# A change to a kernel

A Trainium2 kernel in raw Bass. Each change is traced through the code before it is run; then its result is given, and at the end why.

## The inputs

From the reference program:

~~~python
kernel_name = 'mk_metaformer_d2_conv_nchw128_r2_36a2cf'
~~~

The reference program's inputs, by name, type and shape:

~~~text
x: float32 [4, 64, 128, 128]
L0_conv_s_ll: float32 [64]
L0_conv_s_lh: float32 [64]
L0_conv_s_hl: float32 [64]
L0_conv_s_hh: float32 [64]
L0_conv_w1: float32 [64, 256]
L0_conv_b1: float32 [64]
L0_conv_w2: float32 [256, 64]
L0_conv_b2: float32 [256]
L0_ffn_gate_w: float32 [32, 64]
L0_ffn_gate_b: float32 [32]
L0_ffn_weight1: float32 [32, 65, 256]
L0_ffn_weight2: float32 [32, 257, 64]
L1_conv_w_ud: float32 [64, 64, 9]
L1_conv_w_du: float32 [64, 64, 9]
L1_conv_w_lr: float32 [64, 64, 9]
L1_conv_w_rl: float32 [64, 64, 9]
L1_ffn_router_w: float32 [64, 8]
L1_ffn_router_b: float32 [8]
L1_ffn_expert_w: float32 [8, 64, 64]
L1_ffn_expert_b: float32 [8, 64]
~~~

## The kernel

This version passes the check below. Parts that the changes do not touch are left out, as marked.

~~~python
import numpy as np
import concourse.bass as bass
from concourse import mybir
from contextlib import ExitStack
F32 = mybir.dt.float32
F32R = mybir.dt.float32r
BF16 = mybir.dt.bfloat16
U32 = mybir.dt.uint32
ACT = mybir.ActivationFunctionType
ALU = mybir.AluOpType
AXX = mybir.AxisListType.X
P = 128
B, C, H, W = 4, 64, 128, 128
HP, WP = H // 2, W // 2
JR = 4
N = JR * W
NG = HP // JR
CHUNKS = NG * B
SLOT = B * HP * WP
TOK = HP * W
E0, HID, K0 = 32, 256, 8
XBUFS = 10
E1 = 8
TAPS = 9
ND = 5
PAD = 8
# ... lines 27 to 32 left out
def wait(engine, sem, count):
    if not isinstance(count, int) or count > 0:
        engine.wait_ge(sem, count)
def settle(engine, sem):
    engine.sem_inc(sem, 1)
def pipelined(engine, step, total, unroll, lag, tail=0, head=1):
# ... lines 39 to 49 left out
class Chain:
    def __init__(self, engine, sem, base=0, count=0):
        self.engine, self.sem, self.base, self.count = engine, sem, base, count
    def __call__(self, instruction):
        self.count += 1
        instruction.then_inc(self.sem, 1)
        self.engine.wait_ge(self.sem, self.base + self.count)
def bcast(ap, axis, count):
    out = ap.unsqueeze(axis)
    shape = list(out.shape)
    shape[axis] = count
    return out.to_broadcast(shape)
class Mem:
    def __init__(self, nc, ctx, phase):
# ... lines 64 to 69 stand in the diff
        return self.ctx.enter_context(self.nc.semaphore(f"{self.phase}_{name}"))
    def sems(self, name, n):
        return [self.sem(f"{name}{i}") for i in range(n)]
MIX_LOADS = 2 + 12 + 1 + 2
def load_mixture(sp, g, a):
    def load(dst, src):
        sp.dma_start(dst, src, allow_slow_non_contiguous=True).then_inc(g.mix_loaded, 16)
# ... lines 77 to 82 left out
class Views:
    def __init__(self, tensor, at):
        self.tensor, self.at = tensor, at
    def take(self, *shape, parts=P):
        n = int(np.prod(shape))
        v = self.tensor[0:parts, self.at:self.at + n]
        self.at += n
        assert self.at <= self.tensor.shape[1]
        if len(shape) == 1:
            return v
        names = "abcde"[:len(shape)]
        sizes = {c: s for c, s in zip(names, shape)}
        return v.rearrange(f"p ({' '.join(names)}) -> p {' '.join(names)}", **sizes)
def setup_block0(nc, g, a):
    with ExitStack() as ctx:
# ... lines 98 to 110 left out
        loaded, ident_ready, const_ready = m.sem("loaded"), m.sem("ident"), m.sem("const")
        turned, gate_blocks, gate_centred = m.sem("turned"), m.sem("gblk"), m.sem("gcen")
        rec_ready, rec_turned, exp_ready, chain, done = (
            m.sem("rec"), m.sem("recT"), m.sem("es"), m.sem("chain"), m.sem("done"))
        g.setup_sems = [loaded, ident_ready, const_ready, turned, gate_blocks, gate_centred, rec_ready, rec_turned,
                        exp_ready, chain, done]
        NL = 2 * 8 + 1 + 4 + 1
        with nc.Block() as block:
            @block.sync
            def _(sp):
                def load(dst, src):
                    sp.dma_start(dst, src, allow_slow_non_contiguous=True).then_inc(loaded, 16)
                for h in range(2):
                    part = slice(h * C, h * C + C)
                    load(w1n[:, :, h], a["w1"].rearrange("o (j c) -> o j c", j=4))
                    load(gwn[:, h], a["gate_w"])
                    load(w2n[part, :, 0:C], a["w2"].rearrange("(j c) o -> c j o", j=4))
                    load(w2n[part, :, C:C + 1], a["b2"].rearrange("(j c o) -> c j o", j=4, o=1))
                    for j, s in enumerate(("s_ll", "s_lh", "s_hl", "s_hh")):
                        load(s4[part, j:j + 1], a[s].rearrange("(c o) -> c o", o=1))
                load(g.b1[0:C], a["b1"].rearrange("(c o) -> c o", o=1))
                for q in range(4):
                    load(g.gate_b[q * E0:q * E0 + E0, :], a["gate_b"].rearrange("(e o) -> e o", o=1))
                load(g.w2bias, a["weight2"][:, HID:HID + 1, :].rearrange("e h o -> e (h o)"))
                sp.wait_ge(loaded, 16 * NL)
            @block.gpsimd
            def _(pool):
                pool.memset(g.ident, 0.0).then_inc(ident_ready, 1)
                pool.wait_ge(ident_ready, 1)
                pool.affine_select(out=g.ident, in_=g.ident, compare_op=ALU.not_equal, fill=1.0,
                                   base=0, pattern=[[-1, P]], channel_multiplier=1).then_inc(ident_ready, 1)
            @block.vector
            def _(dve):
# ... lines 144 to 170 left out
                dve.tensor_tensor(g.Cm[:], g.ident, g.J[:], ALU.subtract).then_inc(const_ready, 1)
                dve.wait_ge(loaded, 16 * NL)
# ... lines 173 to 178 left out
                dve.wait_ge(turned, 1)
# ... lines 180 to 200 left out
            def _(act):
                act.wait_ge(loaded, 16 * NL)
                act.activation(es[:], s4[:], ACT.Exp).then_inc(exp_ready, 1)
            @block.tensor
            def _(pe):
                pe.wait_ge(ident_ready, 2)
                pe.wait_ge(loaded, 16 * NL)
                for j in range(4):
                    pe.transpose(psT[:, j * C:j * C + C], w1n[:, j].rearrange("o h c -> o (h c)"), g.ident[0:C, 0:C])
                pe.transpose(psG[:, 0:E0], gwn[:].rearrange("e h c -> e (h c)"), g.ident[0:E0, 0:E0]).then_inc(turned, 1)
                pe.wait_ge(rec_ready, 1)
                for v in range(2):
                    last = pe.transpose(psB[:, v * P:v * P + P], bcomb[:, v].rearrange("p r c -> p (r c)"), g.ident)
                last.then_inc(rec_turned, 1)
                pe.wait_ge(const_ready, 1)
                pe.wait_ge(gate_blocks, 1)
                pe.matmul(psG[:, 256:256 + 2 * E0], g.Cm[:], gtb[:], start=True, stop=True,
                          ).then_inc(gate_centred, 1)
def wavelet_mixer(nc, g, a):
    AHEAD = 3
    LAG = 5
    PAIRS = CHUNKS // 2
    with ExitStack() as ctx:
        m = Mem(nc, ctx, "wm")
        xc = [m.ps("xc0"), m.ps("xc1")]
# ... lines 226 to 243 left out
        with nc.Block() as block:
# ... lines 245 to 285 left out
            def _(pe):
# ... lines 287 to 318 left out
                def token_centre(c):
                    wait(pe, s["x1"], c + 1)
                    wait(pe, s["tsquared"], c)
                    pe.matmul(tc[:], g.Cm[:], buf(c), start=True, stop=True).then_inc(s["tcentred"], 1)
# ... lines 323 to 350 left out
            def _(act):
                load_ln_exp(nc, act)
                def square(c):
                    wait(act, s["centred"], c + 1)
                    wait(act, s["parts"], c - 1)
                    act.activation(sq[c % 2], xc[c % 2][:], ACT.Square).then_inc(s["squared"], 1)
                def log_of_variance(c):
                    wait(act, s["var"], c + 1)
                    wait(act, s["normed"], c - 1)
# ... lines 360 to 363 left out
                def copy_low(c):
                    wait(act, s["low"], c + 1)
                    wait(act, s["rec"], c - 1)
                    act.activation(lowS[c % 2], tv[:, 0:N // 2], ACT.Identity, bias=g.b1[:]).then_inc(s["low_s"], 1)
# ... lines 368 to 391 left out
            def _(pool):
                def low_of_square(c):
                    wait(pool, s["high"], c + 1)
                    pool.tensor_tensor(sq_lo[:], sq[c % 2], sq_hi[:].bitcast(F32), ALU.subtract).then_inc(s["parts"], 1)
                def low_of_x(c):
                    wait(pool, s["xhigh"], c + 1)
                    wait(pool, s["centred"], c - 1)
                    pool.tensor_tensor(xl[c % 2][:], buf(c), xh[c % 2][:].bitcast(F32), ALU.subtract
                                       ).then_inc(s["xparts"], 1)
                for c in range(2):
                    low_of_x(c)
                for c in steps:
                    if now(c):
                        low_of_square(c)
                    if now(c + 2):
                        low_of_x(c + 2)
            @block.vector
            def _(dve):
                dve.tensor_copy(Cmr[:], g.Cm[:]).then_inc(exact_ready, 1)
# ... lines 411 to 425 left out
                def normalise(c):
                    wait(dve, s["rstd"], c + 1)
                    wait(dve, s["low"], c - 1)
                    dve.tensor_tensor(nn[c % 2], xc[c % 2][:], rr[c % 2], ALU.mult).then_inc(s["normed"], 1)
# ... lines 430 to 433 left out
                def scale_logits(pair):
# ... lines 435 to 437 left out
                    at = p * (TOK + PAD) + k * N
                    dve.tensor_tensor(g.E[:, at:at + N], lg[:], trs, ALU.mult).then_inc(s["glog"], 1)
                def block_top(pair):
                    k, p = divmod(pair, B // 2)
                    at = p * (TOK + PAD) + k * N
# ... lines 443 to 446 left out
                for c in range(CHUNKS + LAG + 1):
# ... lines 448 to 455 left out
                    if c >= 7 and c % 2 == 1:
                        block_top((c - 7) // 2)
                    if now(c - 1):
# ... lines 459 to 464 stand in the diff
        v.take(P), v.take(2 * E0), v.take(E0, B), v.take(1), v.take(K0), v.take(2))
    g.small_at = v.at
# ... lines 467 to 473 stand in the diff
        ex = Views(g.X, 0).take(2 * TOK + PAD)
        v = Views(g.X, g.small_at)
        gath, xcg = v.take(2, K0, C), v.take(2, K0, C)
        sqg = gath
        mx, own, oth = v.take(2, 8), v.take(2, 17), v.take(2, 17)
        mg, nb, zt, rz = v.take(2), v.take(2), v.take(2), v.take(2)
# ... lines 480 to 484 left out
        mean, var, pooled = v.take(2, K0), v.take(2, K0), v.take(2, C)
        hT = v.take(2, E0 * B)
        hid = g.W1[:, 0:ROUNDS, :]
        idx = m.sb("idx", [P, 2, K0], U32)
        jdx = m.sb("jdx", [P, 2, K0], U32)
# ... lines 490 to 495 stand in the diff
            m.sem(n) for n in ("chain", "swr", "sw", "nb", "exp", "pk", "sw2", "rows", "gath"))
        indexed, vln, vexp, pooled_r, poolT, pT_r, hid_r, hT_r, out_r, oT_r, outT_r, done = (
            m.sem(n) for n in ("mi", "vln", "vexp", "pool", "poolT", "pT", "hid", "hT", "out", "oT", "outT", "dn"))
        hid_s, hid_t, removed, padded_r, shared, mixed = g.setup_sems[2:8]
        pair_of = [g.E[:, 0:TOK], g.E[:, TOK + PAD:2 * TOK + PAD]]
        rest_of = [g.E[:, 0:TOK + PAD], g.E[:, TOK:2 * TOK + PAD]]
        data_of = [ex[:, 0:TOK], ex[:, TOK + PAD:2 * TOK + PAD]]
        padded = [ex[:, 0:TOK + PAD], ex[:, TOK:2 * TOK + PAD]]
# ... lines 504 to 509 stand in the diff
            def _(dve):
                link = Chain(dve, chain)
                dve.memset(pT[C:C + 1], 1.0).then_inc(padded_r, 1)
                for p in range(2):
                    last = dve.max(out=mx[:, p], in_=g.cand[:, p])
# ... lines 515 to 520 left out
                dve.tensor_scalar(nb, nb, g.gate_b[:], None, ALU.add).then_inc(biased, 1)
                for p in range(2):
# ... lines 523 to 526 left out
                    dve.tensor_scalar(rows[:, p], own[:, p, K0:2 * K0], 2.0, base[:, p:p + 1],
                                      ALU.mult, ALU.add).then_inc(rows_ready, 1)
# ... lines 529 to 531 left out
                dve.tensor_scalar(own[:, :, K0:2 * K0], jf, hpc, None, ALU.add).then_inc(packed, 1)
# ... lines 533 to 535 left out
                shape = [P, 2, K0, K0]
# ... lines 537 to 554 left out
                dve.wait_ge(gathered, 16 * 2 * K0)
# ... lines 556 to 570 left out
                dve.tensor_tensor(pair_of[0][:, SHARE:TOK], data_of[0][:, SHARE:TOK], pair_of[0][:, SHARE:TOK],
                                  ALU.subtract).then_inc(done, 1)
                dve.tensor_tensor(pair_of[1], data_of[1], pair_of[1], ALU.subtract).then_inc(done, 1)
                dve.wait_ge(done, 2)
            @block.scalar
            def _(act):
                load_ln_exp(nc, act)
                act.wait_ge(biased, 1)
                for p in range(2):
                    act.activation(own[:, p, 0:K0], mx[:, p], ACT.Exp, bias=nb[:, p:p + 1]).then_inc(exped, 1)
# ... lines 581 to 586 stand in the diff
                act.activation(var, var, ACT.Exp, scale=-0.5).then_inc(vexp, 1)
                act.activation(warm[:], g.eps[:, 0:1], ACT.Gelu)
                act.wait_ge(padded_r, 3)
                act.wait_ge(poolT, 1)
                act.activation(pT[0:C, :, 0:B], psp[0:C, 0:P].rearrange("p (b e) -> p e b", b=B), ACT.Copy
                               ).then_inc(pT_r, 1)
                for r in range(0, ROUNDS, 2):
                    act.wait_ge(hid_r, r + 2)
                    act.activation(hid[:, r:r + 2], psh[:, r * HID:(r + 2) * HID].rearrange("p (r n) -> p r n", r=2),
                                   ACT.Copy).then_inc(hid_s, 1)
                turned = psh[:].rearrange("p (r t j x) -> p t r j x", r=ROUNDS, t=2, j=GROUPS)
# ... lines 598 to 603 left out
                src = psp[0:C, 256:256 + E0 * B].rearrange("p (e a b) -> p a b e", e=E0, a=2)
# ... lines 605 to 615 left out
                act.wait_ge(mixed, 1)
            @block.gpsimd
            def _(pool):
# ... lines 619 to 624 stand in the diff
                        pool.indirect_dma_start(
                            out=gath[:, p, i, :], out_offset=None,
# ... lines 627 to 633 stand in the diff
                pool.wait_ge(shared, 1)
            @block.tensor
# ... lines 636 to 641 stand in the diff
                pe.wait_ge(pooled_r, 1)
                for p in range(2):
                    last = pe.matmul(psp[0:C, p * 2 * E0:(p + 1) * 2 * E0], pooled[:, p], sel64,
# ... lines 645 to 654 left out
                for r in range(ROUNDS):
                    pe.wait_ge(hid_s, r // 2 + 1)
                    for t in range(2):
                        at = r * HID + t * P
# ... lines 659 to 674 left out
def apply_and_first_scan(nc, g, a):
    BEHIND = 11
    LINES = 128
    PAIRS = CHUNKS // 2
    STEPS = (LINES + BEHIND + 3) // 4
    SWITCH = CHUNKS // 2
    with ExitStack() as ctx:
        m = Mem(nc, ctx, "af")
# ... lines 683 to 689 stand in the diff
        s.update(zip(("hi", "full", "lo", "conv"), g.scan_sems[0][:4]))
        s.update(zip(("high", "parts"), g.setup_sems[0:2]))
        Xv = g.X[:].rearrange("p (s n) -> p s n", s=2)
        Xl = g.X[:].rearrange("p (s b j w) -> p s b j w", s=2, b=B, j=HP)
# ... lines 694 to 699 stand in the diff
            return (sq_late if n >= SWITCH else sq_early)[n % 2]
        def buf(n):
            return (late if n >= SWITCH else early)[n % B]
# ... lines 703 to 707 left out
        with nc.Block() as block:
            @block.sync
            def _(sp):
                def load(n):
# ... lines 712 to 719 stand in the diff
                    if n + 2 < CHUNKS:
# ... lines 721 to 726 stand in the diff
            def _(pe):
                def convolve(n):
                    out = ps[n % 2][:, 0:B * 64].rearrange("p (b w) -> p b w", b=B)
                    pe.wait_ge(s["hi"], n)
                    for t in (g.Tlo[0], g.Thi[0]):
# ... lines 732 to 734 left out
                    pe.wait_ge(s["lo"], n)
# ... lines 736 to 739 left out
                def delta(n):
                    k, p = divmod(n // 2, 2)
                    at = p * (TOK + PAD) + k * N
# ... lines 743 to 747 left out
                    last.then_inc(s["delta"], 2)
                def centre(n):
                    wait(pe, s["x2"], n + 1)
                    wait(pe, s["normed"], n - 1)
                    src = buf(n).rearrange("p (q v) -> p v q", v=2)
                    for h, v in ((0, 0), (1, 1), (0, 1), (1, 0)):
                        rows = slice(h * C, h * C + C)
# ... lines 755 to 757 left out
                def variance(n):
                    wait(pe, s["parts"], n + 1)
                    wait(pe, s["high"], n + 1)
                    wait(pe, s["lnv"], n)
                    wait(pe, s["x2"], min(n // 2 * 2 + (4 if n % 2 else 2), CHUNKS))
                    pe.matmul(vv[:], Jr[:], sq_hi[n % 2][:], start=True, stop=False)
                    pe.matmul(vv[:], Jr[:], sq_lo[:], start=False, stop=True).then_inc(s["var"], 1)
                for t in range(STEPS):
                    for i in range(4):
# ... lines 767 to 769 left out
                        if i == 0 and t < PAIRS:
                            delta(2 * t)
                        if i == 1 and t < PAIRS:
                            centre(2 * t)
                        if i == 2 and 1 <= t <= PAIRS:
                            variance(2 * t - 1)
# ... lines 776 to 781 stand in the diff
                def square(n):
                    wait(act, s["centred"], n + 1)
                    wait(act, s["normed"], n - 1)
                    act.activation(halves(sq(n)), xc[n % 2], ACT.Square).then_inc(s["squared"], 1)
                    wait(act, s["var"], n - 1)
                    act.activation(halves(sq_hi[n % 2][:]), xc[n % 2], ACT.Square).then_inc(s["high"], 1)
                def rstd(n):
                    wait(act, s["var"], n + 1)
                    act.activation(sq(n), vv[:], ACT.Ln, bias=g.eps[:, 0:1]).then_inc(s["lnv"], 1)
                    act.wait_ge(s["lnv"], n + 1)
                    act.activation(sq(n), sq(n), ACT.Exp, scale=-0.5).then_inc(s["rstd"], 1)
                for t in range(PAIRS + 1):
                    if t < PAIRS:
                        square(2 * t)
                    if t >= 1:
                        rstd(2 * t - 1)
                    if t < PAIRS:
                        rstd(2 * t)
# ... lines 800 to 805 stand in the diff
                    wait(pool, s["var"], n)
                    pool.tensor_tensor(sq_lo[:], sq(n), sq_hi[n % 2][:].bitcast(F32), ALU.subtract
                                       ).then_inc(s["parts"], 1)
            @block.vector
            def _(dve):
                def split(x, n):
                    wait(dve, s["full"], n)
                    dve.wait_ge(s["hi"], n + 1)
                    dve.tensor_tensor(g.yl[:, :, inner], x, g.yh[:, :, inner].bitcast(F32), ALU.subtract
                                      ).then_inc(s["lo"], 1)
                def scan_line(n):
                    x = Xl[:, n % 2, :, n // 2:n // 2 + 1, :].rearrange("p b j w -> p b (j w)")
                    if n == 0:
                        wait(dve, s["normed"], B)
                        dve.tensor_copy(g.yh[:, :, inner], x).then_inc(s["hi"], 1)
# ... lines 821 to 824 left out
                    if n % (2 * JR) == 0:
                        wait(dve, s["normed"], (n // (2 * JR) + 1) * B)
                    dve.scalar_tensor_tensor(g.yh[:, :, inner], conv, 0.0, x, ALU.max, ALU.add
                                             ).then_inc(s["hi"], 1)
                    dve.scalar_tensor_tensor(x, conv, 0.0, x, ALU.max, ALU.add).then_inc(s["full"], 1)
                    split(x, n)
                def add_delta(n):
                    dve.wait_ge(s["delta"], n + 1)
                    dve.wait_ge(xin[n % B], n // B * 16 + 16)
                    dve.tensor_tensor(buf(n), dl[n % 2][:], buf(n), ALU.add).then_inc(s["x2"], 1)
                def norm(n):
                    k, b = divmod(n, B)
                    at = b * HP * WP + k * (JR * WP)
# ... lines 838 to 923 stand in the diff
        m = Mem(nc, ctx, f"s{i}")
        ps = [m.ps(f"ps{r}") for r in range(2)]
        hi_ready, full_ready, lo_ready, conv_done, turned, staged = g.scan_sems[i % 2]
        Xv = g.X[:].rearrange("p (s b j w) -> p s b j w", s=2, b=B, j=HP)
# ... lines 928 to 932 left out
                return Xv[:, slot, :, bass.ds(j, 1), :].rearrange("p b j w -> p b (j w)")
            return Xv[:, slot, :, :, bass.ds(j, 1)].rearrange("p b j w -> p b (j w)")
        def place(n):
# ... lines 936 to 945 stand in the diff
                        load_mixture(sp, g, a)
            @block.tensor
            def _(pe):
                def step(k, r):
                    n = 2 * k + r
                    out = ps[r][:, 0:B * 64].rearrange("p (b w) -> p b w", b=B)
                    pe.wait_ge(hi_ready, n)
                    for t in (g.Tlo[i], g.Thi[i]):
                        for d in range(ND):
                            pe.matmul(out, t[:, d * P:d * P + P], g.yh[:, :, d:d + 64],
                                      start=(t is g.Tlo[i] and d == 0), stop=False)
                    pe.wait_ge(lo_ready, n)
                    for d in range(ND):
                        last = pe.matmul(out, g.Thi[i][:, d * P:d * P + P], g.yl[:, :, d:d + 64],
# ... lines 960 to 966 stand in the diff
            def _(dve):
                def split(x, n):
                    wait(dve, full_ready, n + (1 if turn else 0))
                    dve.wait_ge(hi_ready, n + 1)
                    dve.tensor_tensor(g.yl[:, :, inner], x, g.yh[:, :, inner].bitcast(F32), ALU.subtract
                                      ).then_inc(lo_ready, 1)
                def step(n):
                    j, slot = place(n)
                    x = line(j, slot) if vertical else xs[n % RING][:]
                    dve.wait_ge(conv_done, n)
                    if not vertical:
                        dve.wait_ge(staged, n)
                    conv = ps[n % 2][:, 0:B * 64].rearrange("p (b w) -> p b w", b=B)
                    dve.scalar_tensor_tensor(g.yh[:, :, inner], conv, 0.0, x, ALU.max, ALU.add
                                             ).then_inc(hi_ready, 1)
                    full = x
                    if turn:
                        full = g.ybuf[slot][:]
                        wait(dve, turned, n // 2)
                    dve.scalar_tensor_tensor(full, conv, 0.0, x, ALU.max, ALU.add
                                             ).then_inc(full_ready, 1)
                    split(full, n)
                j, slot = place(0)
                x = line(j, slot)
                dve.tensor_copy(g.yh[:, :, inner], x).then_inc(hi_ready, 1)
# ... lines 992 to 999 stand in the diff
                    def pair_of_rows(k):
                        act.wait_ge(full_ready, 2 * k + 2)
                        for h in range(2):
                            for v in range(2):
                                dst = Xv[h * C:h * C + C, v, :, bass.ds(63 - k, 1), :]
                                last = act.activation(dst.rearrange("p b j w -> p b (j w)"),
                                                      g.ybuf[h][v * C:v * C + C], ACT.Copy)
                        last.then_inc(turned, 1)
                    pair_of_rows(0)
                    with act.Fori(1, 64) as k:
                        pair_of_rows(k)
            else:
                @block.scalar
                def _(act):
                    stored = turned
                    def fetch(n):
                        wait(act, stored, n - RING)
                        act.activation(xs[n % RING][:], line(*place(n)), ACT.Copy).then_inc(staged, 1)
                    def store(n):
                        act.wait_ge(full_ready, n)
                        act.wait_ge(lo_ready, n + 1)
                        act.activation(line(*place(n)), xs[n % RING][:], ACT.Copy).then_inc(stored, 1)
                    for n in range(1, RING - 1):
                        fetch(n)
                    for n in range(1, LINES):
                        if n + RING - 2 < LINES:
                            fetch(n + RING - 2)
                        store(n)
def top2_mixture(nc, g, a, y_out):
# ... lines 1029 to 1031 left out
    TILES = N // P
# ... lines 1033 to 1036 left out
    PAIRS = CHUNKS // 2
# ... lines 1038 to 1040 left out
    with ExitStack() as ctx:
# ... lines 1042 to 1063 left out
        po = [m.ps(f"po{i}") for i in range(2)]
        pg = [m.ps(f"pg{i}", (P, 2 * N)) for i in range(2)]
        x2_in, nd_in = ([[m.sem(f"{n}{u}{i}") for i in range(2)] for u in range(2)] for n in ("x2i", "nd"))
        y_st = m.sems("yst", 2)
        s = {n: m.sem(n) for n in (
# ... lines 1069 to 1071 left out
        chain, pool_chain, act_chain, chain0, prep_done = (
            m.sem(n) for n in ("chain", "pchain", "achain", "chain0", "prepd"))
# ... lines 1074 to 1076 left out
        def xview(t, i):
            k, u = divmod(t, 2)
            at = (2 * u + i) * HP * WP + k * (JR * WP)
# ... lines 1080 to 1088 left out
        with nc.Block() as block:
            @block.sync
            def _(sp):
# ... lines 1092 to 1126 left out
                for i in range(2):
                    sp.wait_ge(y_st[i], 16 * 2 * PAIRS)
            @block.tensor
            def _(pe):
# ... lines 1131 to 1137 left out
                def tiles(t, i):
                    n = 2 * t + i
                    wait(pe, s["xcs"], n + 1)
                    for bank, t0, done, free in order:
# ... lines 1142 to 1144 left out
                        for v in range(2):
                            at = (t0 + v) * P
# ... lines 1147 to 1158 left out
                def broadcast(t, q):
# ... lines 1160 to 1163 left out
                    for h in range(2):
                        at = h * E1 + 2 * ep
# ... lines 1166 to 1200 left out
            def _(act):
# ... lines 1202 to 1214 left out
                def read_tiles(t, i):
# ... lines 1216 to 1219 left out
                    for bank, t0, done, free in order:
                        wait(act, s[done], n + 1)
                        rows = (i * TILES + t0) * 2
# ... lines 1223 to 1266 left out
            def _(pool):
# ... lines 1268 to 1289 left out
                def split(t):
# ... lines 1291 to 1302 left out
                    pool.tensor_tensor(gp[u][:, :, 2], gp[u][:, :, 1].bitcast(F32), none, ALU.add).then_inc(s["gates"], 1)
# ... lines 1304 to 1321 left out
            def _(dve):
# ... lines 1323 to 1360 left out
                def choose(t, n):
                    revb = rev[:].unsqueeze(1).to_broadcast(wide)
                    def linked(instruction, count):
                        instruction.then_inc(chain, 1)
                    def before(count):
                        dve.wait_ge(chain, t * LINKS + count)
# ... lines 1367 to 1369 left out
                    elif n == 1:
                        before(1)
                        dve.tensor_tensor(L[:], L[:], over(m1[:]), ALU.subtract).then_inc(s["shifted"], 1)
# ... lines 1373 to 1425 left out
def metaformer_kernel(nc, a, out):
    g = Shared()
    with ExitStack() as ctx:
# ... lines 1429 to 1431 left out
        g.x2s = nc.dram_tensor("x2s", [CHUNKS, P, N], F32).ap()
        g.Cm, g.Jr = m.sb("Cm", [P, P]), m.sb("J", [P, P], F32R)
        g.J = g.Jr[:].bitcast(F32)
        g.eps = m.sb("eps", [P, 2])
# ... lines 1436 to 1442 stand in the diff
        g.xr = [v.take(N) for _ in range(XBUFS)]
        g.sq, g.rr, g.nn, g.tsq = ([v.take(N) for _ in range(2)] for _ in range(4))
        g.lowS = [v.take(N // 2) for _ in range(2)]
        g.ts = [v.take(N) for _ in range(4)]
        g.trs = v.take(N)
        v = Views(g.X, 2 * (TOK + PAD))
        g.W1, g.W2 = v.take(E0, HID), v.take(E0, 2, C)
        g.ident, g.Alow, g.Brec, g.Gc = v.take(P), v.take(2, C), v.take(2, P), v.take(2 * E0)
        g.w2bias = v.take(C, parts=E0)
        g.small_at = v.at
# ... lines 1453 to 1478 stand in the diff
           "b2": "L0_conv_b2", "gate_w": "L0_ffn_gate_w", "gate_b": "L0_ffn_gate_b",
           "weight1": "L0_ffn_weight1", "weight2": "L0_ffn_weight2", "w_ud": "L1_conv_w_ud",
           "w_du": "L1_conv_w_du", "w_lr": "L1_conv_w_lr", "w_rl": "L1_conv_w_rl",
# ... lines 1482 to 1496 left out
~~~

## The check

Each version is built for the chip and then run in the instruction-level simulator with its race detector on. The run must end, and the outputs must be finite and agree with the reference within bounds. A version can fail by a data race, a semaphore race, a deadlock, NaN or inf, wrong values, a read of memory that it has not written, or a refusal by the build. The simulator fills memory that was never written with NaN and refuses most reads of bytes that still belong to an earlier tile. The race detector takes semaphore waits and drains, with what follows from them, as order. Queue order serves between TensorE's matmuls and transposes, except in the row-tile case below; on another engine it does not order a compute instruction's write after an earlier compute instruction's read, whatever the distance. It also counts as data races, when nothing orders them, two engines on one PSUM bank and 32-partition quadrant, reads included; two matmuls from different row tiles of one tiling mode into one bank and quadrant; and two Pool instructions in which different Q7 cores both read or both write the same 16 partitions, the cores being counted from each operand's start partition. A wait on an engine's compute instruction covers its earlier compute instructions. Most reads of SBUF or PSUM bytes last written under another tensor's name are refused, padding included.

## Change 1, to the kernel above

~~~diff
--- before.py
+++ after.py
@@ -64,6 +64,8 @@
         self.nc, self.ctx, self.phase = nc, ctx, phase
     def sb(self, name, shape, dt=F32):
         return self.ctx.enter_context(self.nc.sbuf_tensor(f"{self.phase}_{name}", shape, dt))
+    def right(self, name, shape, dt=F32):
+        return self.ctx.enter_context(self.nc.sbuf_tensor(f"{self.phase}_{name}", shape, dt, side="right"))
     def ps(self, name, shape=(P, 512), dt=F32):
         return self.ctx.enter_context(self.nc.psum_tensor(f"{self.phase}_{name}", list(shape), dt))
     def sem(self, name):
@@ -459,6 +461,36 @@
                         normalise(c - 1)
                     if now(c - 3):
                         copy_tokens(c - 3)
+W_NAMES = ("w_ud", "w_du", "w_lr", "w_rl")
+def tap_blocks(t, pi):
+    Tv = t.rearrange("p (d po c) -> p d po c", d=ND, po=2)
+    rows = slice(pi * C, pi * C + C)
+    if pi == 0:
+        return [(Tv[rows, 0:5, 0, :], 0, 5), (Tv[rows, 1:5, 1, :], 1, 4)]
+    return [(Tv[rows, 0:4, 0, :], 1, 4), (Tv[rows, 0:5, 1, :], 0, 5)]
+def tap_pieces(g, i, taps_of):
+    for pi in range(2):
+        his, los = tap_blocks(g.Thi[i][:], pi), tap_blocks(g.Tlo[i][:], pi)
+        for (hi, t0, taps), (lo, _, _) in zip(his, los):
+            yield hi, lo, taps_of[pi * C:pi * C + C, t0:t0 + 2 * taps - 1:2, :]
+def load_taps(sp, g, a, i, wn):
+    for h in range(2):
+        sp.dma_start(wn[:, h], a[W_NAMES[i]].rearrange("o c t -> o (c t)")).then_inc(g.taps_loaded, 16)
+def turn_taps(pe, g, i, wn, ident, out):
+    pe.wait_ge(g.taps_loaded, 32 * (i + 1) if i < 2 else 32 * len(W_NAMES))
+    wv = wn.rearrange("o h (c t) -> o t (h c)", t=TAPS)
+    for t in range(TAPS):
+        last = pe.transpose(out[:, t * C:t * C + C], wv[:, t], ident)
+    last.then_inc(g.taps_turned, 1)
+def taps_high(dve, g, i, piece):
+    hi, _, src = piece
+    dve.wait_ge(g.taps_cleared, i + 1)
+    dve.wait_ge(g.taps_turned, i + 1)
+    dve.tensor_copy(hi, src).then_inc(g.taps_hi, 1)
+def taps_low(dve, g, i, piece):
+    hi, lo, src = piece
+    dve.wait_ge(g.taps_hi, 4 * (i + 1))
+    dve.tensor_tensor(lo, src, hi.bitcast(F32), ALU.subtract).then_inc(g.taps_lo, 1)
 def choice_constants(g):
     v = Views(g.X, g.small_at)
     g.swapm, g.sel64, g.sele, g.hpc, g.thr, g.base = (
@@ -467,7 +499,7 @@
 def expert_choice(nc, g, a):
     GROUPS = 4
     ROUNDS = E0 // GROUPS
-    SHARE = 6 * N
+    SHARE = 5 * N
     with ExitStack() as ctx:
         m = Mem(nc, ctx, "ec")
         swapm, sel64, sele, hpc, thr, base = g.swapm, g.sel64, g.sele, g.hpc, g.thr, g.base
@@ -490,6 +522,7 @@
         rows = m.sb("rows", [P, 2, K0], U32)
         pT = m.sb("pT", [P, E0, 32])
         warm = m.sb("warm", [P, 1])
+        wn, wf = m.sb("wn", [C, 2, C * TAPS]), m.sb("wf", [P, TAPS, C])
         psw, psp, pst = (m.ps(n) for n in ("psw", "psp", "pst"))
         psh = m.ps("psh", (P, ROUNDS * HID))
         chain, swap_ready, swapped, biased, exped, packed, swapped2, rows_ready, gathered = (
@@ -504,6 +537,7 @@
         with nc.Block() as block:
             @block.sync
             def _(sp):
+                load_taps(sp, g, a, 0, wn)
                 for sem in g.scan_sems[1][4:6]:
                     sp.sem_clear(sem)
             @block.vector
@@ -581,6 +615,13 @@
                 for p in range(2):
                     act.activation(data_of[p], pair_of[p], ACT.Exp, bias=nb[:, p:p + 1],
                                    accum_out=own[:, p, 16:17]).then_inc(exped, 1)
+                act.wait_ge(g.taps_turned, 1)
+                act.activation(wf[:], psh[:, 0:TAPS * C].rearrange("p (t c) -> p t c", t=TAPS), ACT.Copy
+                               ).then_inc(g.taps_copied, 1)
+                act.wait_ge(g.taps_cleared, 1)
+                act.wait_ge(g.taps_copied, 1)
+                for hi, _, src in tap_pieces(g, 0, wf):
+                    act.activation(hi, src, ACT.Copy).then_inc(g.taps_hi, 1)
                 act.wait_ge(vln, 1)
                 act.activation(var, var, ACT.Ln, bias=g.eps[:, 1:2]).then_inc(vexp, 1)
                 act.wait_ge(vexp, 1)
@@ -619,6 +660,9 @@
                 pool.memset(ex[:, TOK:TOK + PAD], SENTINEL).then_inc(padded_r, 1)
                 pool.memset(pT[0:C], 0.0)
                 pool.memset(g.D[:], 0.0).then_inc(padded_r, 1)
+                for t in (g.yh, g.yl, g.Thi[0]):
+                    pool.memset(t[:].bitcast(F32), 0.0)
+                pool.memset(g.Tlo[0][:].bitcast(F32), 0.0).then_inc(g.taps_cleared, 1)
                 for p in range(2):
                     pool.wait_ge(rows_ready, p + 1)
                     for i in range(K0):
@@ -627,7 +671,13 @@
                             in_=g.x1tok.rearrange("b j w (h c) -> (b j w h) c", h=2),
                             in_offset=bass.IndirectOffsetOnAxis(ap=rows[:, p, i:i + 1], axis=0),
                         ).then_inc(gathered, 16)
+                pool.wait_ge(g.taps_cleared, 1)
+                pool.wait_ge(gathered, 16 * 2 * K0)
                 pool.wait_ge(pooled_r, 1)
+                pool.wait_ge(g.taps_hi, 4)
+                for hi, lo, src in tap_pieces(g, 0, wf):
+                    pool.tensor_tensor(lo, src, hi.bitcast(F32), ALU.subtract).then_inc(g.taps_lo, 1)
+                pool.wait_ge(g.taps_lo, 4)
                 pool.wait_ge(removed, 1)
                 pool.tensor_tensor(pair_of[0][:, 0:SHARE], data_of[0][:, 0:SHARE], pair_of[0][:, 0:SHARE],
                                    ALU.subtract).then_inc(shared, 1)
@@ -636,6 +686,7 @@
             def _(pe):
                 pe.wait_ge(swap_ready, 1)
                 pe.matmul(psw[:, 0:2], swapm, mg, start=True, stop=True).then_inc(swapped, 1)
+                turn_taps(pe, g, 0, wn[:], g.ident[0:C, 0:C], psh)
                 pe.wait_ge(packed, 1)
                 pe.matmul(psw[:, 64:98], swapm, own.rearrange("p a b -> p (a b)"), start=True, stop=True
                           ).then_inc(swapped2, 1)
@@ -683,7 +734,8 @@
         sq_hi, sq_lo, Jr = [m.sb(f"sqh{i}", [P, N], F32R) for i in range(2)], m.sb("sql", [P, N], F32R), g.Jr
         dl = [m.ps(f"dl{i}") for i in range(2)]
         vv = dl[1]
-        xc = [m.ps(f"xc{u}", (P, 2 * N))[:].rearrange("p (h n) -> p h n", h=2)[:, :, 0:N // 2] for u in range(2)]
+        banks = [m.ps(f"xc{u}", (P, 2 * N)) for u in range(2)]
+        xc = [t[:].rearrange("p (h n) -> p h n", h=2)[:, :, 0:N // 2] for t in banks]
         ps = [m.ps(f"ps{r}") for r in range(2)]
         xin, x2_out = m.sems("xin", B), m.sems("x2o", B)
         s = {n: m.sem(n) for n in ("delta", "x2", "centred", "squared", "var", "lnv", "rstd", "normed")}
@@ -694,6 +746,9 @@
         early = [Xv[:, 1, (b + 1) * HP * WP - N:(b + 1) * HP * WP] for b in range(B)]
         late = [g.E[:, b * N:b * N + N] for b in range(B)]
         inner = slice(2, 2 + 64)
+        spare = Views(g.E, 6 * N)
+        wn, unit = spare.take(2, C * TAPS, parts=C), spare.take(C, parts=C)
+        FREE = 4 * PAIRS - BEHIND
         sq_early = [Xv[:, 0, (b + 1) * HP * WP - N:(b + 1) * HP * WP] for b in range(2)]
         sq_late = [g.E[:, (B + b) * N:(B + b) * N + N] for b in range(2)]
         def sq(n):
@@ -712,8 +767,6 @@
                     wait(sp, x2_out[n % B], n // B * 16)
                     wait(sp, s["centred"], n - B + 1)
                     sp.dma_start(buf(n), g.x1s[n:n + 1].rearrange("t p n -> p (t n)")).then_inc(xin[n % B], 16)
-                for sem in g.weight_sems:
-                    sp.sem_clear(sem)
                 for n in range(2):
                     load(n)
                 for n in range(CHUNKS):
@@ -721,6 +774,8 @@
                         load(n + 2)
                     wait(sp, s["x2"], n + 1)
                     sp.dma_start(g.x2s[n:n + 1].rearrange("t p n -> p (t n)"), buf(n)).then_inc(x2_out[n % B], 16)
+                    if n == CHUNKS - B:
+                        load_taps(sp, g, a, 1, wn)
                 for b in range(B):
                     sp.wait_ge(x2_out[b], 16 * NG)
             @block.tensor
@@ -776,6 +831,10 @@
                         if i == 3 and t < PAIRS:
                             variance(2 * t)
                             centre(2 * t + 1)
+                        if n == FREE:
+                            pe.wait_ge(s["normed"], CHUNKS - 1)
+                            pe.wait_ge(g.unit_ready, 1)
+                            turn_taps(pe, g, 1, wn, unit, banks[0])
             @block.scalar
             def _(act):
                 load_ln_exp(nc, act)
@@ -800,6 +859,8 @@
                         square(2 * t + 1)
             @block.gpsimd
             def _(pool):
+                pool.memset(g.Thi[1][:].bitcast(F32), 0.0)
+                pool.memset(g.Tlo[1][:].bitcast(F32), 0.0).then_inc(g.taps_cleared, 1)
                 for n in range(CHUNKS):
                     pool.wait_ge(s["high"], n + 1)
                     pool.wait_ge(s["squared"], n + 1)
@@ -838,86 +899,25 @@
                     dve.wait_ge(s["rstd"], n + 1)
                     dve.tensor_tensor(Xv[:, :, at:at + JR * WP], xc[n % 2], halves(sq(n)), ALU.mult
                                       ).then_inc(s["normed"], 1)
+                pieces = list(tap_pieces(g, 1, banks[0][:, 0:TAPS * C].rearrange("p (t c) -> p t c", t=TAPS)))
                 for t in range(STEPS):
                     for i in range(4):
                         n = line(t, i)
                         if n is not None:
                             scan_line(n)
+                            if n == FREE - 4:
+                                dve.wait_ge(s["delta"], CHUNKS - 2)
+                                dve.tensor_tensor(unit, g.Cm[0:C, 0:C], g.J[0:C, 0:C], ALU.add).then_inc(g.unit_ready, 1)
+                            if FREE + 2 <= n < FREE + 6:
+                                taps_high(dve, g, 1, pieces[n - FREE - 2])
+                            if FREE + 6 <= n < FREE + 10:
+                                taps_low(dve, g, 1, pieces[n - FREE - 6])
                         if i < 2 and t < PAIRS:
                             add_delta(2 * t + i)
                         if i == 2 and 1 <= t <= PAIRS:
                             norm(2 * t - 1)
                         if i == 3 and t < PAIRS:
                             norm(2 * t)
-def scan_weights(nc, g, a, passes, in_x):
-    with ExitStack() as ctx:
-        m = Mem(nc, ctx, f"sw{passes[0]}")
-        v = Views(g.X, 0)
-        wn = {i: v.take(2, C * TAPS, parts=C) if in_x else m.sb(f"wn{i}", [C, 2, C * TAPS]) for i in passes}
-        wf = [v.take(TAPS, C) if in_x else m.sb(f"wf{i}", [P, TAPS, C]) for i in range(2)]
-        ident = v.take(P) if in_x else m.sb("id", [P, P])
-        loads = 16 * 2 * len(passes)
-        psa, psb = ([m.ps(f"{n}{i}") for i in range(2)] for n in ("a", "b"))
-        loaded, idr, turned, copied, chain, done, pads = g.weight_sems
-        A8 = 8
-        def blocks(t, pi):
-            Tv = t.rearrange("p (d po c) -> p d po c", d=ND, po=2)
-            rows = slice(pi * C, pi * C + C)
-            if pi == 0:
-                return [(Tv[rows, 0:5, 0, :], 0, 5), (Tv[rows, 1:5, 1, :], 1, 4)]
-            return [(Tv[rows, 0:4, 0, :], 1, 4), (Tv[rows, 0:5, 1, :], 0, 5)]
-        with nc.Block() as block:
-            @block.sync
-            def _(sp):
-                for i in passes:
-                    w = ("w_ud", "w_du", "w_lr", "w_rl")[i]
-                    for h in range(2):
-                        sp.dma_start(wn[i][:, h], a[w].rearrange("o c t -> o (c t)")).then_inc(loaded, 16)
-                sp.wait_ge(loaded, loads)
-            @block.tensor
-            def _(pe):
-                pe.wait_ge(loaded, loads)
-                pe.wait_ge(idr, 1)
-                for n, i in enumerate(passes):
-                    wait(pe, copied, n - 1)
-                    wv = wn[i][:].rearrange("o h (c t) -> o t (h c)", t=TAPS)
-                    for t in range(TAPS):
-                        dst = psa[n % 2][:, t * C:t * C + C] if t < A8 else psb[n % 2][:, 0:C]
-                        last = pe.transpose(dst, wv[:, t], ident[0:C, 0:C])
-                    last.then_inc(turned, 1)
-            @block.scalar
-            def _(act):
-                for n in range(len(passes)):
-                    act.wait_ge(turned, n + 1)
-                    wait(act, done, n - 1)
-                    act.activation(wf[n % 2][:, 0:A8], psa[n % 2][:].rearrange("p (t c) -> p t c", t=A8), ACT.Copy)
-                    act.activation(wf[n % 2][:, A8], psb[n % 2][:, 0:C], ACT.Copy).then_inc(copied, 1)
-            @block.vector
-            def _(dve):
-                link = Chain(dve, chain)
-                dve.tensor_tensor(ident[:], g.Cm[:], g.J[:], ALU.add).then_inc(idr, 1)
-                if not in_x:
-                    dve.memset(g.rt[:], 0.0).then_inc(pads, 1)
-                for t in (g.yh, g.yl):
-                    dve.memset(t[:].bitcast(F32), 0.0).then_inc(pads, 1)
-                for n, i in enumerate(passes):
-                    for t in (g.Thi[i], g.Tlo[i]):
-                        Tv = t[:].rearrange("p (d po c) -> p d po c", d=ND, po=2)
-                        dve.memset(Tv[0:C, 0, 1, :].bitcast(F32), 0.0)
-                        dve.memset(Tv[C:P, ND - 1, 0, :].bitcast(F32), 0.0)
-                    dve.wait_ge(copied, n + 1)
-                    for pi in range(2):
-                        for dst, t0, taps in blocks(g.Thi[i][:], pi):
-                            last = dve.tensor_copy(dst, wf[n % 2][pi * C:pi * C + C, t0:t0 + 2 * taps - 1:2, :])
-                    link(last)
-                    for pi in range(2):
-                        his = blocks(g.Thi[i][:], pi)
-                        for (dst, t0, taps), (hi, _, _) in zip(blocks(g.Tlo[i][:], pi), his):
-                            last = dve.tensor_tensor(dst, wf[n % 2][pi * C:pi * C + C, t0:t0 + 2 * taps - 1:2, :],
-                                                     hi.bitcast(F32), ALU.subtract)
-                    last.then_inc(done, 1)
-                dve.wait_ge(pads, 2 if in_x else 3)
-                dve.wait_ge(done, len(passes))
 def scan_pass(nc, g, a, i):
     vertical, reverse, turn = i < 2, i % 2 == 1, i == 1
     with ExitStack() as ctx:
@@ -936,10 +936,16 @@
             k, r = divmod(n, 2)
             return (63 - k, 1 - r) if reverse else (k, r)
         inner = slice(2, 2 + 64)
+        NEXT = (2, 3) if i == 1 else ()
+        wn = {q: m.sb(f"wn{q}", [C, 2, C * TAPS]) for q in NEXT}
+        turned_taps = {q: m.ps(f"tp{q}", (P, 2 * N)) for q in NEXT}
+        unit = m.sb("unit", [C, C])
         with nc.Block() as block:
             if i in (1, 2):
                 @block.sync
                 def _(sp):
+                    for q in NEXT:
+                        load_taps(sp, g, a, q, wn[q][:])
                     for sem in g.scan_sems[1 - i % 2]:
                         sp.sem_clear(sem)
                     if i == 2:
@@ -960,7 +966,15 @@
                                          start=False, stop=(d == ND - 1))
                     last.then_inc(conv_done, 1)
                 step(0, 1)
-                with pe.Fori(1, 64) as k:
+                first = 1
+                for q in NEXT:
+                    with pe.Fori(first, first + 4) as k:
+                        for r in range(2):
+                            step(k, r)
+                    first += 4
+                    pe.wait_ge(g.unit_ready, 2)
+                    turn_taps(pe, g, q, wn[q][:], unit[:], turned_taps[q])
+                with pe.Fori(first, 64) as k:
                     for r in range(2):
                         step(k, r)
             @block.vector
@@ -992,8 +1006,25 @@
                 if turn:
                     dve.tensor_copy(g.ybuf[slot][:], x).then_inc(full_ready, 1)
                 split(x, 0)
+                if i == 1:
+                    dve.memset(g.rt[:], 0.0)
+                    dve.tensor_tensor(unit[:], g.Cm[0:C, 0:C], g.J[0:C, 0:C], ALU.add).then_inc(g.unit_ready, 1)
+                pieces = {q: list(tap_pieces(g, q, turned_taps[q][:, 0:TAPS * C].rearrange("p (t c) -> p t c", t=TAPS)))
+                          for q in NEXT}
                 for n in range(1, LINES):
                     step(n)
+                    for q in NEXT:
+                        at = n - (12 if q == 2 else 22)
+                        if 0 <= at < 4:
+                            taps_high(dve, g, q, pieces[q][at])
+                        if 4 <= at < 8:
+                            taps_low(dve, g, q, pieces[q][at - 4])
+            if NEXT:
+                @block.gpsimd
+                def _(pool):
+                    for q in NEXT:
+                        pool.memset(g.Thi[q][:].bitcast(F32), 0.0)
+                        pool.memset(g.Tlo[q][:].bitcast(F32), 0.0).then_inc(g.taps_cleared, 1)
             if turn:
                 @block.scalar
                 def _(act):
@@ -1436,7 +1467,8 @@
         g.b1, g.b2c, g.gate_b = m.sb("b1", [P, 1]), m.sb("b2c", [P, 2]), m.sb("gate_b", [P, 1])
         g.experts_loaded, g.settled = m.sem("experts_loaded"), m.sem("settled")
         g.mix_loaded = m.sem("mix_loaded")
-        g.weight_sems = [m.sem(f"w_{n}") for n in ("ld", "id", "tn", "cp", "ch", "dn", "pads")]
+        g.taps_loaded, g.unit_ready, g.taps_turned, g.taps_copied, g.taps_hi, g.taps_lo, g.taps_cleared = (
+            m.sem(f"w_{n}") for n in ("ld", "id", "tn", "cp", "hi", "lo", "clr"))
         g.scan_sems = [[m.sem(f"{n}{r}") for n in ("hi", "full", "lo", "conv", "turned", "staged")] for r in range(2)]
         g.X = m.sb("X", [P, 2 * SLOT])
         v = Views(g.X, 0)
@@ -1453,26 +1485,32 @@
         with ExitStack() as early:
             me = Mem(nc, early, "g")
             g.E = me.sb("E", [P, 2 * TOK + PAD])
-            g.cand = me.sb("cand", [P, B // 2, NG * K0])
-            choice_constants(g)
-            setup_block0(nc, g, a)
-            wavelet_mixer(nc, g, a)
-            g.D = me.sb("D", [P, B // 2, P])
-            expert_choice(nc, g, a)
-            g.Thi, g.Tlo = ({0: me.sb(n, [P, ND * P], F32R)} for n in ("Th", "Tl"))
-            g.yh, g.yl = me.sb("yh0", [P, B, 68], F32R), me.sb("yl0", [P, B, 68], F32R)
-            scan_weights(nc, g, a, (0,), True)
+            g.Thi, g.Tlo = {}, {}
+            g.yh, g.yl = m.right("yh", [P, B, 68], F32R), m.right("yl", [P, B, 68], F32R)
+            with ExitStack() as choice:
+                mc = Mem(nc, choice, "g")
+                g.cand = mc.right("cand", [P, B // 2, NG * K0])
+                choice_constants(g)
+                setup_block0(nc, g, a)
+                wavelet_mixer(nc, g, a)
+                g.D = me.sb("D", [P, B // 2, P])
+                g.Thi[0], g.Tlo[0] = me.sb("Thi0", [P, ND * P], F32R), me.sb("Tlo0", [P, ND * P], F32R)
+                expert_choice(nc, g, a)
+            second = ctx.enter_context(ExitStack())
+            ms = Mem(nc, second, "g")
+            g.Thi[1], g.Tlo[1] = ms.right("Thi1", [P, ND * P], F32R), ms.right("Tlo1", [P, ND * P], F32R)
             apply_and_first_scan(nc, g, a)
         g.wexp, g.bn = m.sb("wexp", [P, E1 // 2, C]), m.sb("bn", [12 * E1, C])
         g.rbias, g.rt = m.sb("rbias", [P, E1]), m.sb("rt", [P, 2 * E1])
         with ExitStack() as mid:
             mm = Mem(nc, mid, "g")
-            g.Thi, g.Tlo = ({i: mm.sb(f"{n}{i}", [P, ND * P], F32R) for i in (1, 2, 3)} for n in ("Thi", "Tlo"))
-            g.yh, g.yl = mm.sb("yh", [P, B, 68], F32R), mm.sb("yl", [P, B, 68], F32R)
+            for i in (2, 3):
+                g.Thi[i], g.Tlo[i] = mm.sb(f"Thi{i}", [P, ND * P], F32R), mm.sb(f"Tlo{i}", [P, ND * P], F32R)
             g.ybuf = [mm.sb(f"yb{r}", [P, B, 64]) for r in range(2)]
-            scan_weights(nc, g, a, (1, 2, 3), False)
             for i in (1, 2, 3):
                 scan_pass(nc, g, a, i)
+                if i == 1:
+                    second.close()
         top2_mixture(nc, g, a, out)
 _INPUTS = {"x": "x", "s_ll": "L0_conv_s_ll", "s_lh": "L0_conv_s_lh", "s_hl": "L0_conv_s_hl",
            "s_hh": "L0_conv_s_hh", "w1": "L0_conv_w1", "b1": "L0_conv_b1", "w2": "L0_conv_w2",
~~~

### Trace

1. Hunks in order.
- `Mem.right`: SBUF from the right side.
- Tap helpers; semaphores taps_loaded, cleared, turned, copied, hi, lo.
- `SHARE` 6N to 5N.
- `expert_choice`: `wn`, `wf`, taps 0 through `psh`, Pool memsets of `yh`, `yl`, `Thi[0]`, `Tlo[0]`, Pool low parts.
- `apply_and_first_scan`: `banks`, `wn`/`unit` inside `g.E` from 6N, taps 1.
- `scan_weights` and the `weight_sems` clear removed.
- `scan_pass` 1: PSUM `tp2`, `tp3`, taps 2 and 3, `rt` memset, three PE loops.
- `metaformer_kernel`: new semaphores, allocation order, `second` closed after pass 1.

2. Semaphore totals. Each `load_taps` adds 32 to `taps_loaded`. The waits are 32 for taps 0, 64 for taps 1, and 128 for taps 2 and 3, whose four DMAs may mix. Each awaited value is the full total issued so far, so no partial DMA completion can meet it early. `taps_cleared` gains 1 per set (1, 2, 3, 4) and `taps_turned` likewise. `taps_hi` gains 4 per set, with waits at 4, 8, 12, 16. `unit_ready` is 1 in apply and 2 in pass 1. None of these is cleared, and the counts agree.

3. Taps 0, PE and ACT. The nine transposes write columns 0 to 575 of `psh`, and t = 8 starts exactly at column 512, a bank edge. ACT waits `taps_turned` 1, copies to `wf`, waits `taps_cleared` 1 and `taps_copied` 1, then writes four pieces. The pieces `Tv[rows, 0:5, 0]` and `Tv[rows, 1:5, 1]` are disjoint, and the memset fills the missing blocks. Could the later hidden matmuls overwrite `psh` while ACT reads it? They need `pT`, which ACT writes after the `wf` copy with `.then_inc(pT_r, 1)`; the PE wait itself is in left-out lines. The printed dependency orders it if that operand is awaited.

4. Taps 0, Pool. The memset of `Tlo[0]` increments last and `pool.wait_ge(g.taps_cleared, 1)` stands before the subtracts. That matters because a piece starting at partition 64 is served by cores 0 to 3 counted from its start, while the memset used cores 4 to 7. The wait separates those writes. The pieces for pi = 0 and pi = 1 touch different partitions, and `wait_ge(g.taps_lo, 4)` precedes the shared subtract. The Trainium skill's GPSIMD reference says a wait on the producer's completion semaphore is what separates cores. Pool touches only SBUF here: `wf`, hi, lo.

5. Does a cycle arise in `expert_choice`? PE needs `swap_ready` and the DMA. ACT needs PE and the early Pool memsets. Pool's wait for `taps_hi` 4 comes after its gathers, and ACT's taps do not need those gathers. `pooled_r` follows from DVE, which needs `vexp` from ACT after the hi copies. No edge returns. `SHARE` only moves the boundary of two complementary slices.

6. `g.E` reuse in apply. `spare` starts at column 3072; `wn` is 3072..4223 and `unit` 4224..4287. `late` covers 0..2047 and `sq_late` 2048..3071, so nothing overlaps. PE's `delta` reads these columns for p = 0, k = 6..8, that is n = 24 to 35. The load is issued at SP n = 60 after `x2` >= 61, and DVE's `x2` waits `delta`. `unit` is written after `delta` >= 62. Both writes are ordered after the reads.

7. PE at the turn. `FREE` = 128 - 11 = 117. The `line` body is left out; its STEPS and BEHIND constants fit n = 4t + i - 11, giving t = 32, i = 0. The wait `normed` >= 63 means norm(62) is complete, hence the last reader of `xc[0]`. norm(62) falls at DVE t = 31, i = 3, needs var(62) from PE t = 31, i = 3, and ACT reaches rstd(62) before square(63). `variance(63)` comes on PE after the turn, but norm(63) is not what the turn awaits. `unit` at n = 113 needs delta 62, made by `delta(60)` at t = 30. No deadlock.

8. DVE pieces: highs at n = 119..122, lows at 123..126, all below 128. Each high waits `taps_turned` 2. `banks[0]` is read by DVE only, PE now writing `ps` and `vv`. The subtract has one PSUM input and one SBUF input, within the PSUM rule of one PSUM tensor input.

9. Pass 1. PE runs k = 1..4 (n to 9), turns q = 2, k = 5..8 (n to 17), turns q = 3, then k = 9..63. DVE asks for q = 2 at n = 12 and q = 3 at n = 22; by then conv_done 12 and 22 already imply the turns were issued. Lows come at 16..19 and 26..29, with `taps_hi` 12 and 16 reached. PSUM is 2 + 4 = 6 banks. `unit` is Cm + J, 63/64 + 1/64 on the diagonal, exact, as the removed code built it.

10. What the removed block did. It zeroed `yh`, `yl` twice; they are now one tensor, zeroed by Pool in `expert_choice`. Only `inner` = 2..65 is written, so pads 0, 1, 66, 67 stay zero under the same name. `rt` is zeroed in pass 1, and `load_mixture` runs in pass 2, a later block. Last-pass writes already cross a block end: pass 1's ACT writes to `g.X` are read by DVE at once in pass 2, so that end must order them.

11. Lifetimes. Right side: `yh`, `yl`, then `cand` closed, then `Thi1`, `Tlo1` closed after pass 1; this is last-in first-out. `Thi[0]` lives in `early` through apply, and `Thi[1]` survives `early`. The new names are memset before any use.

12. Space. X 131072 + E 65568 = 196640. In `expert_choice`: Cm, J 1024; yh, yl 2176; cand 1024; D 1024; T0 5120; wn 4608; wf 2304; pT 4096; the small tensors a few hundred: about 218.3 KB in thousands of bytes. That exceeds 208 KiB = 212992. Does the builder's limit lie there? The old apply already held 196640 + 1024 + 1024 + 1024 + 5120 + 2176 + 6144 = 213152 before small tensors, and it built, so the limit is larger than 212992. Against 224 KiB = 229376 about 11 KB remain. New apply is about 217.3 KB. `top2_mixture` keeps 2176 bytes more than before, its total being unprinted. Refusal stays possible without being shown.

13. Weighing: no race, count error or cycle was found. The riskiest new access is PE's transposes into `banks[0]`, closed by `pe.wait_ge(s["normed"], CHUNKS - 1)`; the reuse of `g.E` is closed by `x2` and `delta`. The remaining doubt is space. The forecast is a pass.

Verdict before the run: it passes the check (chance of passing: 77 in 100).

### Result

The version passed the check.

## Why change 1 passed

A near version failed with a semaphore race:

~~~text
SemaphoreRace: PE (I-10948) waits for semaphore $103 g_w_ld >= 96, which can be met by SP (I-10872) (incremented it to 80), SP (I-10873) (incremented it to 96) and also by SP (I-10874) (incremented it to 112), SP (I-10875) (incremented it to 128): on hardware the wait may pass after either.
~~~

From that version to this one:

~~~diff
--- before.py
+++ after.py
@@ -478,5 +478,5 @@
         sp.dma_start(wn[:, h], a[W_NAMES[i]].rearrange("o c t -> o (c t)")).then_inc(g.taps_loaded, 16)
 def turn_taps(pe, g, i, wn, ident, out):
-    pe.wait_ge(g.taps_loaded, 32 * (i + 1))
+    pe.wait_ge(g.taps_loaded, 32 * (i + 1) if i < 2 else 32 * len(W_NAMES))
     wv = wn.rearrange("o h (c t) -> o t (h c)", t=TAPS)
     for t in range(TAPS):
~~~

The place most easily broken is the shared DMA count `taps_loaded`. In pass 1, SP runs `for q in NEXT: load_taps(sp, g, a, q, wn[q][:])`, so four DMAs of 16 each are issued with no wait between them, taking the total from 64 to 128.

The near version's `32 * (i + 1)` made PE wait for 96 before turning `wn[2]`. The message says that this can be met by the increments to 80 and 96 and also by those to 112 and 128, which belong to the loads for q = 3. Increments from the q = 3 pair could therefore stand in for a `wn[2]` load still in flight.

The line `32 * (i + 1) if i < 2 else 32 * len(W_NAMES)` makes both late waits 128, the sum of all eight loads, which no subset can reach. For i = 0 and 1 the waits are 32 and 64. Nothing beyond that total is issued in those blocks, and PE's wait for 64 precedes pass 1, so they remain exact.

The message states the rule. The Trainium skill's DMA page gives the same hazard: two DMAs in flight on one semaphore can fill each other's count. A chip run of either version is not run.

The trace in hindsight. The forecast was right. Step 2 decided it: it saw that for taps 2 and 3 the "four DMAs may mix" and that the wait is 128, the full total. Step 13 nevertheless named the `banks[0]` transposes as the riskiest access; the near version's failure was at this count.

Step 6 is false in "p = 0, k = 6..8, that is n = 24 to 35": by `divmod(n // 2, 2)` those are n = 24, 25, 28, 29, 32 and 33. The conclusion stands.

Step 3 rested partly on the left-out PE wait for `pT`, and step 7 on the left-out body of `line`. The pass settles step 12's open doubt: the build accepts the space, `top2_mixture` included.

To carry over. When per-item DMA loads that share one semaphore are issued together without a wait, check that each wait asks for the total of all loads issued by then, since a smaller count can be met by a later item's increments.
